# A change to a kernel

A Trainium2 kernel in raw Bass. Each change is traced through the code before it is run; then its result is given, and at the end why.

## The inputs

From the reference program:

~~~python
kernel_name = 'mk_dlrm_tower_d1_rec_r8_4526d2'
~~~

The reference program's inputs, by name, type and shape:

~~~text
dense_ctx: float32 [512, 16]
ids: int32 [512, 32]
tbl_0: float32 [1250, 32]
tbl_1: float32 [1250, 32]
tbl_2: float32 [1250, 32]
tbl_3: float32 [125000, 32]
tbl_4: float32 [12500, 32]
tbl_5: float32 [1250, 32]
tbl_6: float32 [1000, 32]
tbl_7: float32 [12500, 32]
tbl_8: float32 [1250, 32]
tbl_9: float32 [1000, 32]
tbl_10: float32 [1250, 32]
tbl_11: float32 [125000, 32]
tbl_12: float32 [125000, 32]
tbl_13: float32 [1250, 32]
tbl_14: float32 [1250, 32]
tbl_15: float32 [1000, 32]
tbl_16: float32 [125000, 32]
tbl_17: float32 [125000, 32]
tbl_18: float32 [1250, 32]
tbl_19: float32 [1000, 32]
tbl_20: float32 [1250, 32]
tbl_21: float32 [1000, 32]
tbl_22: float32 [1000, 32]
tbl_23: float32 [12500, 32]
tbl_24: float32 [125000, 32]
tbl_25: float32 [1250, 32]
tbl_26: float32 [12500, 32]
tbl_27: float32 [1250, 32]
tbl_28: float32 [125000, 32]
tbl_29: float32 [1000, 32]
tbl_30: float32 [1000, 32]
tbl_31: float32 [1250, 32]
W_top1: float32 [272, 512]
b_top1: float32 [512]
W_top2: float32 [512, 256]
b_top2: float32 [256]
W_top3: float32 [256, 1]
L0_rec_filter_0: float32 [1, 1024, 128]
L0_rec_filter_1: float32 [1, 4096, 128]
~~~

## The kernel

This version passes the check below. Lines that stand in the diff are not repeated here, as marked.

~~~python
import concourse.bass as bass
from concourse import mybir
from contextlib import ExitStack
P = 128
BATCH, FIELDS, COLS, FEATS = 512, 32, 32, 128
BT = BATCH // P
J = 4
UPT = COLS // J
UNITS = BT * UPT
W = J * P
REP = P // FIELDS
# ... lines 12 to 38 stand in the diff
def steps_of(who, q):
    if q < 0:
        return -sum(OWNER[i % STEPS] == who for i in range(q + 1, 0))
    return sum(OWNER[i % STEPS] == who for i in range(q + 1))
MACS_PU = HB * steps_of("V", STEPS - 1)
SCALED_PU = SUMS * steps_of("S", STEPS - 1)
def tree(n):
    sizes = []
    while n > 2:
# ... lines 48 to 54 stand in the diff
    return q - YB if q >= YB else max(x for x in range(n - YB, n) if x % YB == q) - n
def tower(nc, ids, tables, w1a, w1b, w1s, f1, eye, dense_t, wt1, bt1, wt2, bt2, wt3, out):
    f32, f32r, i32 = mybir.dt.float32, mybir.dt.float32r, mybir.dt.int32
    ALU, ACT, AX = mybir.AluOpType, mybir.ActivationFunctionType, mybir.AxisListType
    ctx = ExitStack()
    with ctx:
        def sb(name, shape, dt=f32):
            return ctx.enter_context(nc.sbuf_tensor(name, shape, dt))
        def sem(name):
            return ctx.enter_context(nc.semaphore(name))
        ids_all = sb("ids_all", [P, BT, FIELDS], i32)
        ids_next = sb("ids_next", [P, FIELDS], i32)
        rows = sb("rows", [P, FIELDS, COLS])
        x = sb("x", [P, UPT, J, FIELDS])
        ident = sb("ident", [P, P])
        xt = sb("xt", [P, P])
        xt_dram = nc.dram_tensor("xt_dram", (2 * FIELDS, J, P), f32, kind="Internal").ap()
        f0 = sb("f0", [P, CHUNKS, FEATS])
        f0s = sb("f0s", [P, FEATS])
# ... lines 74 to 93 stand in the diff
                  .rearrange("p (c n) -> p c n", n=FEATS) for o in range(2)]
# ... lines 95 to 100 stand in the diff
        z2_all = sb("z2_all", [P, BT + 1, FEATS])
        z2_t = sb("z2_t", [P, BATCH])
        dense_p = sb("dense_p", [P, BATCH], f32r)
        wt1_dp = sb("wt1_dp", [P, MLP1], f32r)
        wt1_sb = sb("wt1_sb", [P, 2, MLP1])
        wt2_sb = sb("wt2_sb", [P, MLP1 // P, MLP2])
        wt3_sb = sb("wt3_sb", [P, MLP2 // P])
        bt1_sb = sb("bt1_sb", [P, MLP1 // P])
        bt2_sb = sb("bt2_sb", [P, MLP2 // P])
        h1_size, h2_size = MLP1 // P * BATCH, MLP2 // P * BATCH
        h1 = scratch[:, 0:h1_size].rearrange("p (k b) -> p k b", b=BATCH)
        h2 = scratch[:, h1_size:h1_size + h2_size].rearrange("p (k b) -> p k b", b=BATCH)
# ... lines 113 to 121 stand in the diff
        f0_in = sem("f0_in")
        f1_in = sem("f1_in")
        mlp_in = sem("mlp_in")
        dense_cleared = sem("dense_cleared")
        dense_in = sem("dense_in")
        dense_parted = sem("dense_parted")
        f0_folded = sem("f0_folded")
        f0_parted = sem("f0_parted")
        f1_hi_done = sem("f1_hi_done")
        f1_split = sem("f1_split")
# ... lines 132 to 145 stand in the diff
        hi_done = sem("hi_done")
        lo_done = sem("lo_done")
        z1_added = sem("z1_added")
        z1_reduced = sem("z1_reduced")
        y_ready = sem("y_ready")
        macs = sem("macs")
        scaled_done = sem("scaled_done")
# ... lines 153 to 162 stand in the diff
        h1_done = sem("h1_done")
        h2_ready = sem("h2_ready")
        h2_done = sem("h2_done")
        row_ready = sem("row_ready")
        row_copied = sem("row_copied")
        out_stored = sem("out_stored")
        block = ctx.enter_context(nc.Block())
        def batch_tiles(engine, body):
# ... lines 171 to 176 stand in the diff
            sp.dma_start(ident[:, :], eye).then_inc(eye_in, 16)
            sp.dma_start(fa[:, :, :], w1a).then_inc(f0_in, 16)
            sp.dma_start(fb[:, :, :], w1b).then_inc(f0_in, 16)
            sp.dma_start(f0s[:, :], w1s).then_inc(f0_in, 16)
            sp.dma_start(f1_raw.rearrange("m (h n) -> m h n", n=FEATS),
                         f1.rearrange("(h m) n -> m h n", m=FEATS)).then_inc(f1_in, 16)
            sp.dma_start(wt1_sb[:, :, :], wt1[0:2 * P, :].rearrange("(k p) n -> p k n", p=P)).then_inc(mlp_in, 16)
            sp.dma_start(wt2_sb[:, :, :], wt2.rearrange("(k p) n -> p k n", p=P)).then_inc(mlp_in, 16)
            sp.dma_start(wt3_sb[:, :], wt3).then_inc(mlp_in, 16)
            sp.dma_start(bt1_sb[:, :], bt1).then_inc(mlp_in, 16)
            sp.dma_start(bt2_sb[:, :], bt2).then_inc(mlp_in, 16)
            sp.wait_ge(dense_cleared, 2)
            for g in range(REP):
                part = slice(g * FIELDS, g * FIELDS + DENSE)
# ... lines 191 to 219 stand in the diff
            sp.wait_ge(out_stored, 16)
        @block.gpsimd
        def _(pool):
            def gather(h, ids_tile):
                pool.indirect_dma_start(
                    out=rows[:, h, :], out_offset=None, in_=tables[h],
                    in_offset=bass.IndirectOffsetOnAxis(ap=ids_tile[:, h:h + 1], axis=0)).then_inc(gathered, 16)
            pool.wait_ge(ids_in, 16)
# ... lines 228 to 240 stand in the diff
                                            ALU.add).then_inc(pool_chain, 1)
                    level += 1
                    pool.wait_ge(pool_chain, unit * LEVELS_PU + level)
                if pair == 0:
                    pool.wait_ge(finished, unit + 1)
                nc.gpsimd.tensor_tensor(sums[:, u % 2, 2 * pair:2 * pair + tiles, :], t[:, :, 0, :], t[:, :, 1, :],
                                        ALU.add).then_inc(sums_done, tiles)
            def body(t, last):
                h = 0
# ... lines 250 to 256 stand in the diff
                               tiles=1 if last and u == UPT - 1 and pair == 1 else 2)
                        if not last:
                            for _ in range(GATHERS[u] // 2):
                                gather(h, ids_next)
                                h += 1
# ... lines 262 to 296 stand in the diff
                for u in range(UPT):
                    unit = t * UPT + u
                    look, look2 = not (last and u == UPT - 1), not (last and u >= UPT - 2)
# ... lines 300 to 310 stand in the diff
                        before = bank_before(step)
                        if OWNER[before % STEPS] == "V":
# ... lines 313 to 319 stand in the diff
                        nc.tensor.matmul(bank, hi, f1_hi[:, cols], start=True, stop=False)
                        nc.tensor.matmul(bank, hi, f1_lo[:, cols], start=False, stop=False)
                        nc.tensor.matmul(bank, lo, f1_hi[:, cols], start=False, stop=True).then_inc(y_ready, 1)
# ... lines 323 to 336 stand in the diff
                cols = slice(m * P, (m + 1) * P)
                pe.wait_ge(macs, (BT - 1) * UPT * MACS_PU + MAC0 + HB * steps_of("V", UPT * STEPS - YB + m))
                pe.wait_ge(scaled_done, (BT - 1) * UPT * SCALED_PU + SCALED0
                           + SUMS * steps_of("S", UPT * STEPS - YB + m))
                nc.tensor.matmul(h1_ps[m], wt1_sb[:, 0, cols], z1_all[:, :], start=True, stop=False)
                nc.tensor.matmul(h1_ps[m], wt1_dp[:, cols], dense_p[:, :], start=False, stop=False)
            for part, (lo_t, hi_t) in enumerate(Z2_PARTS):
                b = slice(lo_t * P, hi_t * P)
                if part > 0:
                    transpose_z2(part)
                pe.wait_ge(z2t_copied, part + 1)
                for m in range(MLP1 // P):
                    last = nc.tensor.matmul(h1_ps[m][:, b], wt1_sb[:, 1, m * P:(m + 1) * P], z2_t[:, b],
                                            start=False, stop=(part == 1))
                    if part == 1:
                        last.then_inc(h1_ready, 1)
            pe.wait_ge(macs, MAC0 + UNITS * MACS_PU)
            pe.wait_ge(scaled_done, SCALED0 + UNITS * SCALED_PU)
            for m in range(MLP2 // P):
                for k in range(MLP1 // P):
                    pe.wait_ge(h1_done, k + 1)
                    last = nc.tensor.matmul(h2_ps[m], wt2_sb[:, k, m * P:(m + 1) * P], h1[:, k, :],
                                            start=(k == 0), stop=(k == MLP1 // P - 1))
                last.then_inc(h2_ready, 1)
            for k in range(MLP2 // P):
                pe.wait_ge(h2_done, k + 1)
                last = nc.tensor.matmul(cur_ps[0:1, :], wt3_sb[:, k:k + 1], h2[:, k, :],
                                        start=(k == 0), stop=(k == MLP2 // P - 1))
# ... lines 365 to 381 stand in the diff
            def permute(a, b):
                nc.scalar.copy(x[:, a:b, :, :].rearrange("p g j h -> p (g j) h"),
                               rows[:, :, a * J:b * J].rearrange("p h d -> p d h")).then_inc(permuted, 1)
            act.preload_act_table(ACT.Relu)
            act.sem_inc(scaled_done, SCALED0)
# ... lines 387 to 397 stand in the diff
                for u in range(UPT):
                    unit = t * UPT + u
                    look, look2 = not (last and u == UPT - 1), not (last and u >= UPT - 2)
                    for q in range(STEPS):
                        j, c = q // SPT, q % SPT
                        step = u * STEPS + q
                        if u == EARLY and not last and q == AT_PERMUTE:
                            act.wait_ge(gathered, t * (16 * FIELDS) + 2 * 16 * FIELDS)
                            act.wait_ge(macs, unit * MACS_PU + MAC0)
                            act.wait_ge(scaled_done, unit * SCALED_PU + SCALED0)
                            permute(0, EARLY)
                        if u == 0 and q == AT_PERMUTE:
# ... lines 410 to 419 stand in the diff
                            hi(unit + 1, (u + 1) % 2)
                        if OWNER[q] != "S":
                            continue
                        if c == 0:
                            act.wait_ge(sums_done, unit * J + (j + 1))
                        act.wait_ge(y_ready, t * (UPT * STEPS) + (step + 1))
                        row = HB * OWNER[j * SPT:q].count("S")
                        for r in range(HB):
                            h = c * HB + r
                            mul = nc.scalar.mul(scaled[:, (u % 2) * J + j, row + r, :],
                                                y_ps[step % YB][:, r, :], x[:, u, j, h:h + 1])
                            if (r + 1) % (HB // SUMS) == 0:
                                mul.then_inc(scaled_done, 1)
            batch_tiles(act, body)
# ... lines 434 to 440 stand in the diff
            for m in range(MLP2 // P):
                act.wait_ge(h2_ready, m + 1)
                nc.scalar.activation(h2[:, m, :], h2_ps[m], ACT.Relu, bias=bt2_sb[:, m:m + 1]).then_inc(h2_done, 1)
            act.wait_ge(row_ready, 1)
            nc.scalar.copy(y_row, cur_ps[0:1, :]).then_inc(row_copied, 1)
# ... lines 446 to 465 stand in the diff
                nc.vector.scalar_tensor_tensor(cur_lo[:, parity, :], cur_ps[:, :], 0.0,
                                               cur_hi[:, parity, :].bitcast(f32), ALU.max,
                                               ALU.subtract).then_inc(lo_done, 1)
            def add_z1(unit, u, t):
                flat = z1[:, :, :].rearrange("p j b -> p (j b)")
                if u == 0:
                    nc.vector.tensor_scalar(flat, cur_ps[:, :], 0.0, None, ALU.max).then_inc(z1_added, 1)
                else:
                    dve.wait_ge(z1_added, unit)
                    nc.vector.scalar_tensor_tensor(flat, cur_ps[:, :], 0.0, flat, ALU.max, ALU.add).then_inc(z1_added, 1)
                if u == UPT - 1:
# ... lines 477 to 509 stand in the diff
            nc.vector.tensor_copy(f0p[:, :], f0s[:, :]).then_inc(f0_parted, 1)
            dve.wait_ge(f0_folded, 1)
            nc.vector.tensor_copy(f0[0:FIELDS, 0, :], fa[0:FIELDS, 0, :]).then_inc(f0_folded, 1)
            dve.wait_ge(f0_parted, 1)
            for g in (1, 3):
# ... lines 515 to 527 stand in the diff
            dve.wait_ge(dense_parted, 2)
            for p_, raw, start, width in ((dense_p, dense_raw, 2 * FIELDS, 2 * FIELDS),
                                          (wt1_dp, wt1_d_raw, FIELDS, FIELDS),
                                          (wt1_dp, wt1_d_raw, 3 * FIELDS, FIELDS)):
# ... lines 532 to 566 stand in the diff
                        if start:
                            dve.wait_ge(scaled_done, t * (UPT * SCALED_PU)
                                        + (SCALED0 + SUMS * steps_of("S", u * STEPS + j * SPT - 1) + 1))
# ... lines 570 to 589 stand in the diff
    import concourse.bacc as _bacc
    from concourse import mybir as _mybir
    from concourse.bass_utils import run_bass_kernel_spmd as _run
    nc = _bacc.Bacc("TRN2", target_bir_lowering=False, num_devices=1)
    arrays = {}
    def put(name, a):
        a = _np.ascontiguousarray(a)
        arrays[name] = a
        return nc.dram_tensor(name, a.shape, _mybir.dt.from_np(a.dtype), kind="ExternalInput").ap()
    i = _np.arange(FIELDS)
    s = REP * _np.arange(CHUNKS)[None, :, None] + _np.arange(REP)[:, None, None]
    k = (i[None, None, :] + s) % FIELDS
    pair_a = (i * FIELDS + k).transpose(0, 2, 1).reshape(P, CHUNKS)
    pair_b = (k * FIELDS + i).transpose(0, 2, 1).reshape(P, CHUNKS)
    pair_s = _np.tile(i * FIELDS + (i + FIELDS // 2) % FIELDS, REP)
    filter_0 = _np.asarray(inputs["L0_rec_filter_0"])[0]
    args = [
        put("ids", inputs["ids"]),
        [put(f"tbl_{h}", inputs[f"tbl_{h}"]) for h in range(FIELDS)],
        put("w1a", filter_0[pair_a]),
        put("w1b", filter_0[pair_b]),
        put("w1s", filter_0[pair_s]),
        put("f1", _np.asarray(inputs["L0_rec_filter_1"])[0]),
        put("eye", _np.eye(P, dtype=_np.float32)),
        put("dense_t", _np.asarray(inputs["dense_ctx"]).T),
        put("wt1", inputs["W_top1"]),
        put("bt1", _np.asarray(inputs["b_top1"]).reshape(MLP1 // P, P).T),
        put("wt2", inputs["W_top2"]),
        put("bt2", _np.asarray(inputs["b_top2"]).reshape(MLP2 // P, P).T),
        put("wt3", _np.asarray(inputs["W_top3"]).reshape(MLP2 // P, P).T),
    ]
    out = nc.dram_tensor("out", (BATCH, 1), _mybir.dt.float32, kind="ExternalOutput").ap()
    tower(nc, *args, out)
    r = _run(nc, [arrays], core_ids=[0])
    return r.results[0]["out"]
~~~

## The check

Each version is built for the chip and then run in the instruction-level simulator with its race detector on. The run must end, and the outputs must be finite and agree with the reference within bounds. A version can fail by a data race, a semaphore race, a deadlock, NaN or inf, wrong values, a read of memory that it has not written, or a refusal by the build. The simulator fills memory that was never written with NaN and refuses most reads of bytes that still belong to an earlier tile.

## Change 1, to the kernel above

~~~diff
--- before.py
+++ after.py
@@ -12,27 +12,24 @@
 CHUNKS = (FIELDS // 2) // REP
 LAST = CHUNKS
 PARTS = [(0, 2), (2, CHUNKS), (LAST, LAST + 1)]
-LOADS = [3, 2, 1]
-SPLIT_PART = 1
-SPLIT = slice(*PARTS[SPLIT_PART])
-NSPLIT = SPLIT.stop - SPLIT.start
+NP = len(PARTS)
 HB = 4
 SPT = FIELDS // HB
 STEPS = J * SPT
 SUMS = 2
 YB = 6
 TR = 2 * J
-OWNERS = ["SVSVSVSV", "SVSVSVSS"]
+OWNERS = ["SVSVSVSV", "SVSVSVSV"]
 OWNER = "".join(OWNERS[j // 2] for j in range(J))
 ROWS = max(o.count("S") for o in OWNERS) * HB
 MLP1, MLP2, DENSE = 512, 256, 16
 Z2_PARTS = [(0, BT - 1), (BT - 1, BT)]
-AT_PERMUTE, AT_TRANSPOSE, AT_EVACUATE = 1, 5, 7
-AT_PRODUCT = [0, 1, 3]
-AT_LAYER1 = [5, 11, 12, 16, 19]
-AT_Z_HI, AT_Z_LO = 4, 6
-AT_HI5, AT_LO5, AT_HI, AT_LO, AT_Z1 = 4, 6, 19, 22, 23
-AT_FINISH = [15, 19, 23]
+AT_PERMUTE = 1
+AT_PRODUCT = [2, 5, 8]
+AT_LAYER1 = [6, 8, 10, 12, 17]
+AT_HI5, AT_LO5, AT_HI, AT_LO, AT_Z1 = 10, 12, 20, 22, 23
+AT_TRANSPOSE, AT_EVACUATE, AT_COPY = 18, 21, 0
+AT_FINISH = 30
 EARLY = UPT - 2
 GATHERS = [8, 6, 6, 6, 6, 0, 0, 0]
 MAC0, SCALED0, SUMS0, FINISHED0 = YB * HB, YB * SUMS, TR, 1
@@ -48,7 +45,7 @@
         sizes.append((n, n // 2))
         n -= n // 2
     return sizes
-TREES = [tree(o.count("S") * HB - SUMS) for o in OWNERS]
+TREES = [tree(o.count("S") * HB) for o in OWNERS]
 LEVELS_PU = sum(len(x) for x in TREES)
 def bank_before(q):
     n = UPT * STEPS
@@ -74,20 +71,14 @@
         f0p = sb("f0p", [P, FEATS], f32r)
         a_rows = sb("a_rows", [P, W])
         b_rows = sb("b_rows", [P, CHUNKS + 1, W])
-        z = sb("z", [P, CHUNKS + 1, W])
-        f0_hi = sb("f0_hi", [P, NSPLIT, FEATS], f32r)
-        f0_lo = sb("f0_lo", [P, NSPLIT, FEATS], f32r)
-        z_hi = sb("z_hi", [P, NSPLIT, W], f32r)
-        z_lo = sb("z_lo", [P, NSPLIT, W], f32r)
+        z = sb("z", [P, CHUNKS, W])
         zp = sb("zp", [P, W], f32r)
         f1_hi = sb("f1_hi", [P, FIELDS * FEATS], f32r)
         f1_lo = sb("f1_lo", [P, FIELDS * FEATS], f32r)
         cur_hi = sb("cur_hi", [P, 2, W], f32r)
         cur_lo = sb("cur_lo", [P, 2, W], f32r)
-        acc = sb("acc", [P, 2, SUMS, J, FEATS])
         scaled = sb("scaled", [P, TR, ROWS, FEATS])
         sums = sb("sums", [P, 2, J, FEATS])
-        total = sb("total", [P, J, FEATS])
         scratch = scaled[:, :, :, :].rearrange("p t r n -> p (t r n)")
         f1_raw = scratch[:, 0:FIELDS * FEATS]
         fa, fb = [scratch[:, (FIELDS + o * CHUNKS) * FEATS:(FIELDS + (o + 1) * CHUNKS) * FEATS]
@@ -95,6 +86,11 @@
         raw_end = (FIELDS + 2 * CHUNKS) * FEATS
         dense_raw = scratch[:, raw_end:raw_end + BATCH]
         wt1_d_raw = scratch[:, raw_end + BATCH:raw_end + BATCH + MLP1]
+        first = raw_end + BATCH + MLP1
+        x_twice = scratch[:, first:first + J * 2 * FIELDS].rearrange("p (j f) -> p j f", j=J)
+        x_turned = (scratch[:, first + J * 2 * FIELDS:first + J * 2 * FIELDS + (CHUNKS + 2) * W]
+                    .rearrange("p (c j m) -> p c j m", c=CHUNKS + 2, j=J))
+        a_first = sb("a_first", [P, W])
         z1 = sb("z1", [P, J, P])
         z2 = sb("z2", [P, J, FEATS])
         z1_all = sb("z1_all", [P, BT * P])
@@ -113,9 +109,10 @@
         y_row = scratch[0:1, h1_size + h2_size:h1_size + h2_size + BATCH]
         y_ps = [ctx.enter_context(nc.psum_tensor(f"y_ps{i}", [P, HB, FEATS], f32)) for i in range(YB)]
         cur_ps = ctx.enter_context(nc.psum_tensor("cur_ps", [P, W], f32))
-        xt_ps = ctx.enter_context(nc.psum_tensor("xt_ps", [P, W], f32))
+        a_ps = ctx.enter_context(nc.psum_tensor("a_ps", [P, W], f32))
+        y_flat = [y[:, :, :].rearrange("p h n -> p (h n)") for y in y_ps]
         order = [(UPT * STEPS - YB + k) % YB for k in range(YB)]
-        h1_ps, h2_ps = [[y_ps[bank][:, :, :].rearrange("p h n -> p (h n)") for bank in banks]
+        h1_ps, h2_ps = [[y_flat[bank] for bank in banks]
                         for banks in (order[:MLP1 // P], order[MLP1 // P:])]
         ids_in = sem("ids_in")
         eye_in = sem("eye_in")
@@ -132,14 +129,17 @@
         ids_staged = sem("ids_staged")
         gathered = sem("gathered")
         permuted = sem("permuted")
+        doubled = sem("doubled")
+        turned = [sem(f"turned_by_{who}") for who in ("act", "pool")]
+        first_a = sem("first_a")
+        first_transposed = sem("first_transposed")
+        a_copied = sem("a_copied")
         transposed = sem("transposed")
         xt_ready = sem("xt_ready")
         xt_stored = sem("xt_stored")
-        ab_loaded = [sem(f"ab{part}_loaded") for part in range(len(PARTS))]
+        a_loaded = sem("a_loaded")
+        b_loaded = [sem(f"b{part}_loaded") for part in range(NP)]
         products = sem("products")
-        f0_split = sem("f0_split")
-        z_hi_done = sem("z_hi_done")
-        z_lo_done = sem("z_lo_done")
         hi5_done = sem("hi5_done")
         lo5_done = sem("lo5_done")
         cur_done = sem("cur_done")
@@ -153,10 +153,8 @@
         pool_chain = sem("pool_chain")
         sums_done = sem("sums_done")
         last_sum_done = sem("last_sum_done")
-        finish_chain = sem("finish_chain")
         finished = sem("finished")
         z2_reduced = sem("z2_reduced")
-        cleared = sem("cleared")
         z2t_ready = sem("z2t_ready")
         z2t_copied = sem("z2t_copied")
         h1_ready = sem("h1_ready")
@@ -171,6 +169,11 @@
             with engine.Fori(0, BT - 1) as t:
                 body(t, False)
             body(BT - 1, True)
+        def turn(copy, c):
+            j0 = x_twice[:, :, 0:FIELDS]
+            offset, step = (0, 0) if c < 0 else (FIELDS // 2, 0) if c == LAST else (REP * c, 1)
+            src = bass.AP(j0.tensor, j0.offset + offset, [list(j0.ap[0]), [2 * FIELDS, J], [step, REP], [1, FIELDS]])
+            return copy(x_turned[:, c + 1, :, :].rearrange("p j (g f) -> p j g f", g=REP), src)
         @block.sync
         def _(sp):
             sp.dma_start(ids_all[:, :, :], ids.rearrange("(t p) f -> p t f", p=P)).then_inc(ids_in, 16)
@@ -191,29 +194,35 @@
                 sp.dma_start(dense_raw[part, :], dense_t).then_inc(dense_in, 16)
                 sp.dma_start(wt1_d_raw[part, :], wt1[2 * P:2 * P + DENSE, :]).then_inc(dense_in, 16)
             def spread(unit, first=False):
-                here, stored, made, *read = [v if first else sp.to_reg(v) for v in (
-                    unit + 1, unit * 32 + 32, unit * len(PARTS), *(unit * (16 * n) for n in LOADS))]
+                here, stored, copied, made, loads_done = [v if first else sp.to_reg(v) for v in (
+                    unit, unit * 32, unit - 1, unit * NP, unit * (16 * REP) - 16 * REP)]
                 if not first:
-                    for part in range(len(PARTS)):
-                        sp.wait_ge(ab_loaded[part], read[part])
+                    sp.wait_ge(a_loaded, loads_done)
+                    for part in range(NP):
+                        sp.wait_ge(b_loaded[part], loads_done)
                 sp.wait_ge(xt_ready, here)
                 for half in range(2):
                     dst = xt_dram[half * FIELDS:(half + 1) * FIELDS, :, :]
                     sp.dma_start(bass.AP(dst.tensor, dst.offset, [[P, J], [W, FIELDS], [1, P]]),
                                  xt[:, :]).then_inc(xt_stored, 16)
+                sp.wait_ge(xt_stored, stored)
+                if not first:
+                    sp.wait_ge(a_copied, copied)
+                for g in range(REP):
+                    src = xt_dram[0:FIELDS, :, :]
+                    sp.dma_start(a_rows[g * FIELDS:(g + 1) * FIELDS, :],
+                                 bass.AP(src.tensor, src.offset, [[W, FIELDS], [1, W]])).then_inc(a_loaded, 16)
                 if not first:
                     sp.wait_ge(products, made)
-                def bring(dst, field, turn, part):
-                    src = xt_dram[field:field + FIELDS, :, :]
-                    sp.dma_start(dst, bass.AP(src.tensor, src.offset, [[turn * W, REP], [W, FIELDS], [1, W]])
-                                 ).then_inc(ab_loaded[part], 16)
-                sp.wait_ge(xt_stored, stored)
-                bring(a_rows[:, :], 0, 0, 0)
                 for part, (lo_c, hi_c) in enumerate(PARTS):
-                    for c in range(lo_c, hi_c):
-                        bring(b_rows[:, c, :], REP * c, 0 if c == LAST else 1, part)
-            spread(0, first=True)
-            with sp.Fori(1, UNITS) as unit:
+                    for g in range(REP):
+                        group = slice(g * FIELDS, (g + 1) * FIELDS)
+                        from_row = FIELDS // 2 if lo_c == LAST else REP * lo_c + g
+                        src = xt_dram[from_row:from_row + FIELDS, :, :]
+                        src = bass.AP(src.tensor, src.offset, [[W, FIELDS], [REP * W, hi_c - lo_c], [1, W]])
+                        sp.dma_start(b_rows[group, lo_c:hi_c, :], src).then_inc(b_loaded[part], 16)
+            spread(1, first=True)
+            with sp.Fori(2, UNITS) as unit:
                 spread(unit)
             sp.wait_ge(row_copied, 1)
             sp.dma_start(out.rearrange("b o -> o b"), y_row).then_inc(out_stored, 16)
@@ -228,13 +237,17 @@
             for h in range(FIELDS):
                 gather(h, ids_all[:, 0, :])
             nc.gpsimd.memset(sums[:, 1, :, :], 0.0).then_inc(sums_done, SUMS0)
+            pool.wait_ge(doubled, 2)
+            for c in range(CHUNKS - 1, CHUNKS + 1):
+                turn(nc.gpsimd.tensor_copy, c).then_inc(turned[1], 1)
             def add_up(unit, u, pair, staged=None, tiles=2):
                 if staged is not None:
                     pool.wait_ge(ids_staged, staged)
                 last_step = (u * J + 2 * pair + tiles) * SPT - 1
                 pool.wait_ge(scaled_done, (unit - u) * SCALED_PU + (SCALED0 + SUMS * steps_of("S", last_step)))
+                pool.wait_ge(macs, (unit - u) * MACS_PU + (MAC0 + HB * steps_of("V", last_step)))
                 first = (u % 2) * J + 2 * pair
-                t = scaled[:, first:first + tiles, SUMS:ROWS, :]
+                t = scaled[:, first:first + tiles, :, :]
                 level = sum(len(x) for x in TREES[:pair])
                 for n, half in TREES[pair]:
                     nc.gpsimd.tensor_tensor(t[:, :, 0:half, :], t[:, :, 0:half, :], t[:, :, n - half:n, :],
@@ -250,7 +263,7 @@
                 for u in range(UPT):
                     unit = t * UPT + u
                     if u == 0 and not last:
-                        pool.wait_ge(permuted, t * 2 + 3)
+                        pool.wait_ge(permuted, t * 2 + 4)
                         nc.gpsimd.tensor_copy(ids_next[:, :], ids_all[:, t + 1, :]).then_inc(ids_staged, 1)
                     for pair in range(2):
                         add_up(unit, u, pair, t + 1 if u == 0 and pair == 0 and not last else None,
@@ -262,35 +275,40 @@
             batch_tiles(pool, body)
         @block.tensor
         def _(pe):
-            def transpose(unit, dg, need, first=False):
+            def transpose(unit, dg, need):
                 pe.wait_ge(permuted, need)
-                if not first:
-                    pe.wait_ge(xt_ready, unit)
-                nc.tensor.transpose(xt_ps[:, 0:P], x[:, dg, :, :], ident[:, :]).then_inc(transposed, 1)
+                pe.wait_ge(products, unit * NP)
+                pe.wait_ge(hi5_done, unit)
+                pe.wait_ge(lo5_done, unit)
+                nc.tensor.transpose(a_ps[:, 0:P], x[:, dg, :, :], ident[:, :]).then_inc(transposed, 1)
             def layer1(unit, c, first=False):
                 if c == 0 and not first:
                     pe.wait_ge(z1_added, unit)
                     pe.wait_ge(lo_done, unit)
                     pe.wait_ge(hi_done, unit)
-                if c < SPLIT.start:
-                    pe.wait_ge(products, unit * len(PARTS) + 1)
+                if c < LAST:
+                    part = [lo_c <= c < hi_c for lo_c, hi_c in PARTS].index(True)
+                    pe.wait_ge(products, unit * NP + part + 1)
                     nc.tensor.matmul(cur_ps[:, :], f0[:, c, :], z[:, c, :], start=(c == 0), stop=False)
-                elif c < SPLIT.stop:
-                    k = c - SPLIT.start
-                    pe.wait_ge(z_lo_done, unit + 1)
-                    nc.tensor.matmul(cur_ps[:, :], f0_hi[:, k, :], z_hi[:, k, :], start=False, stop=False)
-                    nc.tensor.matmul(cur_ps[:, :], f0_lo[:, k, :], z_hi[:, k, :], start=False, stop=False)
-                    nc.tensor.matmul(cur_ps[:, :], f0_hi[:, k, :], z_lo[:, k, :], start=False, stop=False)
                 else:
                     pe.wait_ge(lo5_done, unit + 1)
                     nc.tensor.matmul(cur_ps[:, :], f0p[:, :], zp[:, :], start=False, stop=True).then_inc(cur_done, 1)
             pe.wait_ge(eye_in, 16)
-            transpose(0, 0, 1, first=True)
-            transpose(1, 1, 2)
-            pe.wait_ge(f0_split, 2)
+            for c in range(-1, CHUNKS + 1):
+                by_act = c < CHUNKS - 1
+                pe.wait_ge(turned[0] if by_act else turned[1], c + 2 if by_act else c - (CHUNKS - 2))
+                dst = a_ps if c < 0 else y_flat[c]
+                for j in range(J):
+                    last = nc.tensor.transpose(dst[:, j * P:(j + 1) * P], x_turned[:, c + 1, j, :], ident[:, :])
+                last.then_inc(first_transposed, 1)
+                if c < 0:
+                    pe.wait_ge(permuted, 1)
+                    nc.tensor.transpose(y_flat[YB - 1][:, 0:P], x[:, 1, :, :], ident[:, :]).then_inc(first_transposed, 1)
+            pe.wait_ge(f0_folded, 2)
             pe.wait_ge(f0_parted, 3)
             for c in range(CHUNKS + 1):
                 layer1(0, c, first=True)
+            pe.wait_ge(xt_ready, 1)
             pe.wait_ge(f1_split, 1)
             pe.wait_ge(dense_parted, 5)
             def body(t, last):
@@ -300,11 +318,11 @@
                     for q in range(STEPS):
                         j, c = q // SPT, q % SPT
                         step = u * STEPS + q
+                        if look and q in AT_LAYER1:
+                            layer1(unit + 1, AT_LAYER1.index(q))
                         if look2 and q == AT_TRANSPOSE:
                             dg = (u + 2) % UPT
-                            transpose(unit + 2, dg, t * 2 + (4 if u + 2 >= UPT else 2 if dg < EARLY else 3))
-                        if look and q in AT_LAYER1:
-                            layer1(unit + 1, AT_LAYER1.index(q))
+                            transpose(unit + 2, dg, t * 2 + (5 if u + 2 >= UPT else 3 if dg < EARLY else 4))
                         if q == 0:
                             pe.wait_ge(hi_done, unit + 1)
                             pe.wait_ge(lo_done, unit + 1)
@@ -313,7 +331,7 @@
                             pe.wait_ge(macs, t * (UPT * MACS_PU) + (MAC0 + HB * steps_of("V", before)))
                         else:
                             pe.wait_ge(scaled_done, t * (UPT * SCALED_PU) + (SCALED0 + SUMS * steps_of("S", before)))
-                        bank = y_ps[step % YB][:, :, :].rearrange("p h n -> p (h n)")
+                        bank = y_flat[step % YB]
                         cols = slice(c * W, (c + 1) * W)
                         hi = cur_hi[:, u % 2, j * P:(j + 1) * P]
                         lo = cur_lo[:, u % 2, j * P:(j + 1) * P]
@@ -323,14 +341,14 @@
             batch_tiles(pe, body)
             pe.wait_ge(mlp_in, 16 * 5)
             pe.wait_ge(z1_reduced, BT)
-            pe.wait_ge(xt_ready, UNITS)
+            pe.wait_ge(xt_ready, UNITS - 1)
             def transpose_z2(part):
                 lo_t, hi_t = Z2_PARTS[part]
                 pe.wait_ge(z2_reduced, hi_t + 1)
                 if part > 0:
                     pe.wait_ge(z2t_copied, part)
                 for t in range(lo_t, hi_t):
-                    last = nc.tensor.transpose(xt_ps[:, t * P:(t + 1) * P], z2_all[:, t + 1, :], ident[:, :])
+                    last = nc.tensor.transpose(a_ps[:, t * P:(t + 1) * P], z2_all[:, t + 1, :], ident[:, :])
                 last.then_inc(z2t_ready, 1)
             transpose_z2(0)
             for m in range(MLP1 // P):
@@ -365,17 +383,16 @@
             last.then_inc(row_ready, 1)
         @block.scalar
         def _(act):
-            def evacuate(unit, first=False):
-                act.wait_ge(transposed, unit + 1)
-                if not first:
-                    act.wait_ge(xt_stored, unit * 32)
-                nc.scalar.copy(xt[:, :], xt_ps[:, 0:P]).then_inc(xt_ready, 1)
-            def z_high(unit):
-                act.wait_ge(products, unit * len(PARTS) + (SPLIT_PART + 1))
-                nc.scalar.copy(z_hi[:, :, :], z[:, SPLIT, :]).then_inc(z_hi_done, 1)
+            def evacuate(unit):
+                act.wait_ge(transposed, unit - 1)
+                act.wait_ge(xt_stored, unit * 32 - 32)
+                nc.scalar.copy(xt[:, :], a_ps[:, 0:P]).then_inc(xt_ready, 1)
+            def copy_a(unit):
+                act.wait_ge(a_loaded, unit * (16 * REP))
+                nc.scalar.copy(a_ps[:, :], a_rows[:, :]).then_inc(a_copied, 1)
             def hi5(unit):
-                act.wait_ge(products, unit * len(PARTS) + len(PARTS))
-                nc.scalar.copy(zp[:, :], z[:, LAST, :]).then_inc(hi5_done, 1)
+                act.wait_ge(products, unit * NP + NP)
+                nc.scalar.copy(zp[:, :], a_ps[:, :]).then_inc(hi5_done, 1)
             def hi(unit, parity):
                 act.wait_ge(cur_done, unit + 1)
                 nc.scalar.activation(cur_hi[:, parity, :], cur_ps[:, :], ACT.Relu).then_inc(hi_done, 1)
@@ -387,11 +404,20 @@
             act.wait_ge(f1_in, 16)
             nc.scalar.copy(f1_hi[:, :], f1_raw).then_inc(f1_hi_done, 1)
             act.wait_ge(gathered, 16 * FIELDS)
+            for half in range(2):
+                nc.scalar.copy(x_twice[:, :, half * FIELDS:(half + 1) * FIELDS],
+                               rows[:, :, 0:J].rearrange("p h d -> p d h")).then_inc(doubled, 1)
+            for c in range(-1, CHUNKS - 1):
+                if c == 0:
+                    permute(1, 2)
+                turn(nc.scalar.copy, c).then_inc(turned[0], 1)
+                if c == 0:
+                    act.wait_ge(first_transposed, 1)
+                    nc.scalar.copy(a_first[:, :], a_ps[:, :]).then_inc(first_a, 1)
+                    act.wait_ge(first_transposed, 2)
+                    nc.scalar.copy(xt[:, :], y_flat[YB - 1][:, 0:P]).then_inc(xt_ready, 1)
             permute(0, 1)
-            permute(1, EARLY)
-            evacuate(0, first=True)
-            evacuate(1)
-            z_high(0)
+            permute(2, EARLY)
             hi5(0)
             hi(0, 0)
             def body(t, last):
@@ -410,10 +436,10 @@
                             act.wait_ge(macs, unit * MACS_PU + MAC0)
                             act.wait_ge(scaled_done, unit * SCALED_PU + SCALED0)
                             permute(EARLY, UPT)
+                        if look and q == AT_COPY:
+                            copy_a(unit + 1)
                         if look2 and q == AT_EVACUATE:
                             evacuate(unit + 2)
-                        if look and q == AT_Z_HI:
-                            z_high(unit + 1)
                         if look and q == AT_HI5:
                             hi5(unit + 1)
                         if look and q == AT_HI:
@@ -434,7 +460,7 @@
             for part, (lo_t, hi_t) in enumerate(Z2_PARTS):
                 b = slice(lo_t * P, hi_t * P)
                 act.wait_ge(z2t_ready, part + 1)
-                nc.scalar.copy(z2_t[:, b], xt_ps[:, b]).then_inc(z2t_copied, 1)
+                nc.scalar.copy(z2_t[:, b], a_ps[:, b]).then_inc(z2t_copied, 1)
             for m in range(MLP1 // P):
                 act.wait_ge(h1_ready, m + 1)
                 nc.scalar.activation(h1[:, m, :], h1_ps[m], ACT.Relu, bias=bt1_sb[:, m:m + 1]).then_inc(h1_done, 1)
@@ -446,20 +472,28 @@
         @block.vector
         def _(dve):
             def product(unit, part):
-                n = 16 * LOADS[part]
-                chunks = slice(*PARTS[part])
-                dve.wait_ge(ab_loaded[part], unit * n + n)
-                a = a_rows[:, :]
-                a = bass.AP(a.tensor, a.offset, [list(a.ap[0]), [0, chunks.stop - chunks.start], [1, W]])
-                nc.vector.tensor_tensor(z[:, chunks, :], a, b_rows[:, chunks, :], ALU.mult).then_inc(products, 1)
-            def z_low(unit):
-                dve.wait_ge(z_hi_done, unit + 1)
-                nc.vector.tensor_tensor(z_lo[:, :, :], z[:, SPLIT, :], z_hi[:, :, :].bitcast(f32),
-                                        ALU.subtract).then_inc(z_lo_done, 1)
+                n = 16 * REP
+                lo_c, hi_c = PARTS[part]
+                dve.wait_ge(b_loaded[part], unit * n)
+                dve.wait_ge(a_copied, unit)
+                if lo_c == LAST:
+                    nc.vector.tensor_tensor(a_ps[:, :], a_ps[:, :], b_rows[:, LAST, :], ALU.mult).then_inc(products, 1)
+                else:
+                    a = a_ps[:, :]
+                    a = bass.AP(a.tensor, a.offset, [list(a.ap[0]), [0, hi_c - lo_c], [1, W]])
+                    nc.vector.tensor_tensor(z[:, lo_c:hi_c, :], a, b_rows[:, lo_c:hi_c, :],
+                                            ALU.mult).then_inc(products, 1)
+            def first_product(c):
+                dve.wait_ge(first_a, 1)
+                dve.wait_ge(first_transposed, c + 3)
+                dst = a_ps[:, :] if c == LAST else z[:, c, :]
+                made = nc.vector.tensor_tensor(dst, y_flat[c], a_first[:, :], ALU.mult)
+                if any(c == hi_c - 1 for _, hi_c in PARTS):
+                    made.then_inc(products, 1)
             def lo5(unit):
                 half = slice(P // 2, P)
                 dve.wait_ge(hi5_done, unit + 1)
-                nc.vector.tensor_tensor(zp[half, :], z[half, LAST, :], zp[half, :].bitcast(f32),
+                nc.vector.tensor_tensor(zp[half, :], a_ps[half, :], zp[half, :].bitcast(f32),
                                         ALU.subtract).then_inc(lo5_done, 1)
             def lo(unit, parity):
                 dve.wait_ge(hi_done, unit + 1)
@@ -477,33 +511,23 @@
                     dve.wait_ge(z1_added, unit + 1)
                     nc.vector.tensor_reduce(z1_all[:, bass.ts(t, P)], z1[:, :, :].rearrange("p j b -> p b j"),
                                             AX.X, ALU.add).then_inc(z1_reduced, 1)
-            def finish(unit, parity, u, part, final=False):
-                if part == 0:
-                    dve.wait_ge(macs, (unit + 1) * MACS_PU + MAC0)
-                    nc.vector.tensor_tensor(total[:, :, :], acc[:, parity, 0, :, :], acc[:, parity, 1, :, :],
-                                            ALU.add).then_inc(finish_chain, 1)
-                elif part == 1:
-                    dve.wait_ge(sums_done, (unit + 1) * J + SUMS0 - (1 if final else 0))
-                    if final:
-                        dve.wait_ge(last_sum_done, 1)
-                    dve.wait_ge(finish_chain, (unit + 1) * 2 + 1)
-                    nc.vector.tensor_tensor(total[:, :, :], total[:, :, :], sums[:, parity, :, :],
-                                            ALU.add).then_inc(finish_chain, 1)
-                elif part == 2:
-                    dve.wait_ge(finish_chain, (unit + 1) * 2 + 2)
-                    if u == 0:
-                        nc.vector.tensor_scalar(z2[:, :, :], total[:, :, :], 0.0, None, ALU.max).then_inc(finished, 1)
-                    else:
-                        dve.wait_ge(finished, (unit + 1) + FINISHED0)
-                        nc.vector.scalar_tensor_tensor(z2[:, :, :], total[:, :, :], 0.0, z2[:, :, :],
-                                                       ALU.max, ALU.add).then_inc(finished, 1)
+            def finish(unit, parity, u, final=False):
+                dve.wait_ge(sums_done, (unit + 1) * J + SUMS0 - (1 if final else 0))
+                if final:
+                    dve.wait_ge(last_sum_done, 1)
+                if u == 0:
+                    nc.vector.tensor_scalar(z2[:, :, :], sums[:, parity, :, :], 0.0, None, ALU.max).then_inc(finished, 1)
+                else:
+                    dve.wait_ge(finished, (unit + 1) + FINISHED0)
+                    nc.vector.scalar_tensor_tensor(z2[:, :, :], sums[:, parity, :, :], 0.0, z2[:, :, :],
+                                                   ALU.max, ALU.add).then_inc(finished, 1)
             def reduce_z2(unit, slot):
                 dve.wait_ge(finished, (unit + 1) + (FINISHED0 + 1))
                 nc.vector.tensor_reduce(z2_all[:, slot, :], z2[:, :, :].rearrange("p j n -> p n j"),
                                         AX.X, ALU.add).then_inc(z2_reduced, 1)
             nc.vector.memset(dense_raw, 0.0).then_inc(dense_cleared, 1)
             nc.vector.memset(wt1_d_raw, 0.0).then_inc(dense_cleared, 1)
-            nc.vector.memset(acc[:, 1, :, :, :], 0.0).then_inc(macs, MAC0)
+            dve.sem_inc(macs, MAC0)
             nc.vector.memset(z2[:, :, :], 0.0).then_inc(finished, FINISHED0)
             dve.wait_ge(f0_in, 48)
             nc.vector.tensor_tensor(f0[:, :, :], fa[:, :, :], fb[:, :, :], ALU.add).then_inc(f0_folded, 1)
@@ -515,13 +539,6 @@
                 part = slice(g * FIELDS, (g + 1) * FIELDS)
                 nc.vector.tensor_tensor(f0p[part, :], f0s[part, :], f0p[part, :].bitcast(f32),
                                         ALU.subtract).then_inc(f0_parted, 1)
-            dve.wait_ge(f0_folded, 2)
-            nc.vector.tensor_copy(f0_hi[:, :, :], f0[:, SPLIT, :]).then_inc(f0_split, 1)
-            dve.wait_ge(f0_split, 1)
-            nc.vector.tensor_tensor(f0_lo[:, :, :], f0[:, SPLIT, :], f0_hi[:, :, :].bitcast(f32),
-                                    ALU.subtract).then_inc(f0_split, 1)
-            dve.wait_ge(f1_hi_done, 1)
-            nc.vector.tensor_tensor(f1_lo[:, :], f1_raw, f1_hi[:, :].bitcast(f32), ALU.subtract).then_inc(f1_split, 1)
             dve.wait_ge(dense_in, 16 * 2 * REP)
             nc.vector.tensor_copy(dense_p[:, :], dense_raw).then_inc(dense_parted, 1)
             nc.vector.tensor_copy(wt1_dp[:, :], wt1_d_raw).then_inc(dense_parted, 1)
@@ -532,35 +549,33 @@
                 part = slice(start, start + width)
                 nc.vector.tensor_tensor(p_[part, :], raw[part, :], p_[part, :].bitcast(f32),
                                         ALU.subtract).then_inc(dense_parted, 1)
-            for part in range(len(PARTS)):
-                product(0, part)
-            z_low(0)
+            dve.wait_ge(f1_hi_done, 1)
+            dve.wait_ge(gathered, 16 * (FIELDS - 1))
+            nc.vector.tensor_tensor(f1_lo[:, :], f1_raw, f1_hi[:, :].bitcast(f32), ALU.subtract).then_inc(f1_split, 1)
+            for c in range(CHUNKS + 1):
+                first_product(c)
             lo5(0)
             lo(0, 0)
             add_z1(0, 0, 0)
             def body(t, last):
                 for u in range(UPT):
                     unit = t * UPT + u
-                    look, look2 = not (last and u == UPT - 1), not (last and u >= UPT - 2)
+                    look = not (last and u == UPT - 1)
                     for q in range(STEPS):
                         j, c = q // SPT, q % SPT
                         step = u * STEPS + q
-                        if q in AT_FINISH:
-                            finish(unit - 1, (u + 1) % 2, (u - 1) % UPT, AT_FINISH.index(q))
-                        if u == 0 and q == AT_FINISH[-1]:
-                            reduce_z2(unit - 1, t)
+                        if q == AT_FINISH:
+                            finish(unit - 1, (u + 1) % 2, (u - 1) % UPT)
+                            if u == 0:
+                                reduce_z2(unit - 1, t)
                         if look and q in AT_PRODUCT:
                             product(unit + 1, AT_PRODUCT.index(q))
-                        if look and q == AT_Z_LO:
-                            z_low(unit + 1)
                         if look and q == AT_LO5:
                             lo5(unit + 1)
                         if look and q == AT_LO:
                             lo(unit + 1, (u + 1) % 2)
                         if look and q == AT_Z1:
                             add_z1(unit + 1, (u + 1) % UPT, t)
-                        if q == 0:
-                            dve.wait_ge(finished, unit + 1)
                         if OWNER[q] != "V":
                             continue
                         start = "V" not in OWNER[j * SPT:q]
@@ -570,20 +585,19 @@
                         dve.wait_ge(y_ready, t * (UPT * STEPS) + (step + 1))
                         for r in range(HB):
                             h = c * HB + r
-                            a = acc[:, u % 2, r % SUMS, j, :]
-                            begun = scaled[:, (u % 2) * J + j, r, :] if start and r < SUMS else a
+                            a = scaled[:, (u % 2) * J + j, r % SUMS, :]
                             if not (start and r < SUMS):
                                 dve.wait_ge(macs, t * (UPT * MACS_PU)
                                             + (MAC0 + HB * steps_of("V", step - 1) + r - SUMS + 1))
-                            nc.vector.scalar_tensor_tensor(a, y_ps[step % YB][:, r, :], x[:, u, j, h:h + 1], begun,
+                            nc.vector.scalar_tensor_tensor(a, y_ps[step % YB][:, r, :], x[:, u, j, h:h + 1], a,
                                                            ALU.mult, ALU.add).then_inc(macs, 1)
             batch_tiles(dve, body)
             dve.wait_ge(scaled_done, SCALED0 + UNITS * SCALED_PU)
-            last_rows = scaled[:, TR - 1, SUMS:HB * OWNERS[1].count("S"), :].rearrange("p r n -> p n r")
+            dve.wait_ge(macs, MAC0 + UNITS * MACS_PU)
+            last_rows = scaled[:, TR - 1, :, :].rearrange("p r n -> p n r")
             nc.vector.tensor_reduce(sums[:, (UNITS - 1) % 2, J - 1, :], last_rows, AX.X,
                                     ALU.add).then_inc(last_sum_done, 1)
-            for part in range(3):
-                finish(UNITS - 1, (UNITS - 1) % 2, UPT - 1, part, final=True)
+            finish(UNITS - 1, (UNITS - 1) % 2, UPT - 1, final=True)
             reduce_z2(UNITS - 1, BT)
 def kernel(**inputs):
     import numpy as _np
~~~

### Trace

**Step 1. The diff, hunk by hunk.**
- Constants: OWNERS become SVSVSVSV twice, so ROWS = 16; LOADS and SPLIT go; AT_* slots move; TREES becomes tree(16).
- Buffers: `z` loses a chunk; the f0/z hi-lo pairs, `acc` and `total` go; `a_first` comes; `x_twice` and `x_turned` alias `scaled`.
- PSUM: `xt_ps` becomes `a_ps`, and the y banks gain `y_flat` views.
- Semaphores: `doubled`, `turned`, `first_a`, `first_transposed`, `a_copied`, `a_loaded` and `b_loaded` replace the old ones.
- SP: `spread` runs for units 1 to 31.
- Pool: two `turn` copies, a macs wait, and trees over all rows.
- PE: unit 0 is transposed directly; transpose waits change.
- ACT: `x_twice`, `turn`, `copy_a`; `evacuate` reads `a_ps`.
- DVE: products read `a_ps`; macs accumulate into `scaled`; `finish` is one step; `f1_lo` moves behind a `gathered` wait.

**Step 2. Space and aliases.** `scaled` is 8*16*128 = 16384 floats. f1_raw is 0:4096, fa/fb end at 5120, dense_raw at 5632, wt1_d_raw at 6144, `x_twice` at 6400, `x_turned` at 6400 + 6*512 = 9472. All fit without overlap, and total space shrinks. The first mul into `scaled` waits on `y_ready`, behind PE's waits on f1_split, dense_parted and the turned transposes. The aliases are safe against that write.

**Step 3. turn indices.** The largest offset is 4*3 + 3 + 31 = 46, under 64; LAST reaches 47. The step-0 and step-1 patterns stay in one partition. The ACT copies raise `turned[0]` to 4, and PE waits c+2 = 1..4; Pool raises `turned[1]` to 2, and PE waits 1 and 2. The counts match.

**Step 4. Who writes x_twice before turn reads it?** ACT issues two copies, each `.then_inc(doubled, 1)`, columns 0:32 then 32:64 of each j. Pool has `pool.wait_ge(doubled, 2)`. ACT itself goes straight into `turn(nc.scalar.copy, c)`. At c = -1 that reads columns 0:32, the first copy's bytes. At c = 0 it reads columns 0..34, the bytes of both, after turn(-1) and permute(1, 2).

Is there any ACT wait between? The printed order is copy, copy, turn(-1), permute(1,2), turn(0), and only then `act.wait_ge(first_transposed, 1)`. No wait on `doubled` stands on ACT.

Does queue order suffice? The Trainium skill says ScalarE's queue is strict FIFO, but also that a same-engine read after write is not made safe by that; its measurement includes a ScalarE accumulator output read stale as the next scale operand. It reports that one intervening DVE op removes staleness on VectorE, an observation there and not a semaphore edge on ACT. The kernel treats this dependency as needing a wait elsewhere: `dve.wait_ge(z1_added, unit)` before re-reading `z1`, `pool.wait_ge(pool_chain, ...)` between tree levels. This read of `x_twice` is unordered.

**Step 5. PE and ACT start.** PE's c = -1 transposes make first_transposed 1; after permuted 1, bank 5 makes 2; c = 0 makes 3. ACT waits 1 then 2; DVE waits c+3. ACT has issued turn(-1) and permute(1,2) before its wait, so no cycle forms. Bank 5 is reused only after `pe.wait_ge(xt_ready, 1)`, and banks 0 to 4 after the products that lo5(0) implies.

**Step 6. a_ps through the units.** copy_a(1) follows hi(0,0), which needs cur_done 1, which needs lo5_done 1, so DVE has left the bank. product(1, part) waits a_copied 1; hi5(1) waits products 6; lo5(1) waits hi5_done 2. In unit 0 at q = 18, transpose(2) waits products 6, hi5_done 2 and lo5_done 2. evacuate(2) waits transposed 1 and xt_stored 32. copy_a(2) follows it on ACT. Last: evacuate(31) in unit 29, xt_ready 31 = UNITS-1. The bank is never shared at once. Each DVE product has at most one PSUM input, which is legal.

**Step 7. spread.** Unit 1: xt_ready 1, xt_stored 32, a_loaded 64, three b_loaded at 64. Unit 2 waits loads at 64, a_copied 1, products 6. Unit 31 waits 1920, 30 and 93. Every wait is for the whole sum, and DVE's `unit * n` agrees.

**Step 8. macs into scaled.** At j's first V step DVE waits SCALED0 + SUMS*S + 1, covering rows 0 and 1. For r >= 2 it waits on the mac two back. Later ACT steps write rows 4 to 15, disjoint. Pool waits both scaled_done and macs, then trees 16→8→4→2. ACT reuses a tile after sums_done of unit-2, and DVE follows ACT. Closed by the added `pool.wait_ge(macs, ...)`.

**Step 9. finish.** Unit 0 waits sums_done 8 and finished 1, using the zeroed sums[1] and z2. Unit 1 waits 12. Pool's finished >= unit+1 is met by finish(unit-1) in the same unit at q = 30, before DVE reaches the next unit's finish. The end waits 135 and last_sum_done. No cycle.

**Step 10. Layer-1 slots and permuted.** Products at 2, 5, 8, hi5 at 10, lo5 at 12, PE use at 6..12 and 17: each producer needs only earlier steps. permuted is 3 after the start, 4 after u = 0, 5 after u = 6, which fits the raised waits and Pool's t*2+4.

**Step 11. The gathered wait.** `dve.wait_ge(gathered, 16 * (FIELDS - 1))` asks 496 of 512 from 32 gathers in flight on one semaphore. The Trainium skill says DMA completions are not FIFO, so different increments can meet it. It guards no data: f1_lo reads f1_raw, already covered by f1_hi_done. Whether the detector reports it or treats one Pool queue's increments as ordered is not shown. It is a second suspicion.

**Step 12. Weighing.** The dataflow, counts and banks otherwise hold. The `x_twice` read lacks an ordering wait on every schedule, on an engine pair of instructions that share bytes. The 496 wait may be flagged as a semaphore race, with less certainty, since its increments come from one queue. The forecast is a data race on `x_twice` between the ACT copies and ACT's own turn reads.

Verdict before the run: it fails with a data race (chance of passing: 24 in 100).

### Result

The version failed with a semaphore race.

~~~text
SemaphoreRace: DVE (I-5927) waits for semaphore $113 gathered >= 496, which can be met by Pool (I-143) (incremented it to 16), Pool (I-146) (incremented it to 32), Pool (I-149) (incremented it to 48), Pool (I-152) (incremented it to 64), Pool (I-155) (incremented it to 80), Pool (I-158) (incremented it to 96), Pool (I-161) (incremented it to 112), Pool (I-164) (incremented it to 128), Pool (I-167) (incremented it to 144), Pool (I-170) (incremented it to 160), Pool (I-173) (incremented it to 176), Pool (I-176) (incremented it to 192), Pool (I-179) (incremented it to 208), Pool (I-182) (incremented it to 224), Pool (I-185) (incremented it to 240), Pool (I-188) (incremented it to 256), Pool (I-191) (incremented it to 272), Pool (I-194) (incremented it to 288), Pool (I-197) (incremented it to 304), Pool (I-200) (incremented it to 320), Pool (I-203) (incremented it to 336), Pool (I-206) (incr
~~~

## Trying a fix

Step 11 found it: DVE's wait for `gathered >= 496` counts 31 of the 32 first gathers, which Pool's listed instructions post in no fixed order; the list is cut. The wait needs all 512. Step 4's unwaited `x_twice` read leans on queue order likewise, and gets its `doubled` wait.

~~~diff
--- before.py
+++ after.py
@@ -408,4 +408,5 @@
                 nc.scalar.copy(x_twice[:, :, half * FIELDS:(half + 1) * FIELDS],
                                rows[:, :, 0:J].rearrange("p h d -> p d h")).then_inc(doubled, 1)
+            act.wait_ge(doubled, 2)
             for c in range(-1, CHUNKS - 1):
                 if c == 0:
@@ -551,5 +552,5 @@
                                         ALU.subtract).then_inc(dense_parted, 1)
             dve.wait_ge(f1_hi_done, 1)
-            dve.wait_ge(gathered, 16 * (FIELDS - 1))
+            dve.wait_ge(gathered, 16 * FIELDS)
             nc.vector.tensor_tensor(f1_lo[:, :], f1_raw, f1_hi[:, :].bitcast(f32), ALU.subtract).then_inc(f1_split, 1)
             for c in range(CHUNKS + 1):
~~~

At 512 every first gather is counted. Later gathers follow Pool's wait for `permuted`, which ACT raises after its own wait for 512, so they cannot meet DVE's wait early. The first gathers need nothing from DVE, and both `doubled` increments precede ACT's new wait, so no deadlock appears. The main risk is a second fault in `a_ps`, the y banks or the macs that the early stop hid. Chance of passing: 80 in 100.

The patched version passed the check.

The run confirms that 512 in place of 496, with the `doubled` wait, passes; it was not run on a chip, and no run tested the `doubled` hunk alone. The patch cures the race: no first gather is left uncounted. It gives up the overlap of `f1_lo` with the last gather. Dropping the wait would also remove the race, and `f1_hi_done` would still cover the data, but `f1_lo` would no longer be held behind the gathers; no run tested that.

## Why change 1 failed

The deciding rule is that, where several DMAs in flight increment one semaphore, an increment which a wait for at least a count leaves out must be ordered after that wait, or after the increments it counted. The gather left out is ordered after neither. Before the change `f1_lo` had no wait for `gathered`.

For this fault only the checker objects. No gathered row is read there, so the code shows no value on a chip that depends on which gather was late.

The trace in hindsight. Step 11 had the fault in hand, then left open whether the detector "treats one Pool queue's increments as ordered", and step 12 ranked it lower "since its increments come from one queue". That contradicts the rule step 11 had just cited: one queue does not order completions. That the wait guards no data was also no reason to demote it, because a semaphore race concerns which increments satisfy a wait, not which bytes follow it. The contrast with ACT's wait for the full sum was printed.

Step 4's missing wait is a real gap by the code, and the patched version closes it. The message does not mention it and no run tested it alone, so a data race there is likely but not shown. Step 12 was wrong to rank it as the first to be met.

Step 9 also has a slip that does not bear on the fault: with `FINISHED0` at 1, `finish(unit-1)` brings `finished` to unit + 2, so Pool's wait for unit + 1 is met already by `finish(unit-2)`, in the unit before (in unit 0, by the memset of `z2`). Its finding of no cycle stands.

To carry over. When a change adds a wait on a semaphore that several DMAs in flight increment, compare its threshold with the full sum outstanding: a partial count can be met by different increments, even from one issuing queue and even if it only paces work, unless every increment left out is ordered after the wait or after the increments that it counted.
